# Constant set-up moved from Pool to the vector engine, and the waits ahead of some Pool and vector instructions rearranged in the attention and ternary FFN kernel

A Trainium2 kernel in raw Bass, reviewed for correctness before it was run.

## The reference

~~~python
import numpy as np
import jax
import jax.numpy as jnp
def _softmax(x, axis=-1):
    return jax.nn.softmax(x, axis=axis)
def _gelu(x):
    return jax.nn.gelu(x, approximate=True)
def _silu(x):
    return jax.nn.silu(x)
def _sigmoid(x):
    return jax.nn.sigmoid(x)
def _layernorm(x, axis=-1, eps=1e-05):
    m = jnp.mean(x, axis=axis, keepdims=True)
    v = jnp.var(x, axis=axis, keepdims=True)
    return (x - m) / jnp.sqrt(v + eps)
def _scatter_add(tgt, idx, src, axis=0):
    return tgt.at[idx].add(src)
def _segment_sum(src, seg, n):
    return jax.ops.segment_sum(src, seg, n)
kernel_name = 'mk_prb_d1_jaxref_r8_a59249'
def setup_inputs(seed: int=0):
    np.random.seed(seed)
    _w = jnp.asarray
    def _L0_attn_setup():
        import jax, jax.numpy as jnp
        import numpy as np
        B, S, HID = (2, 256, 128)
        H, DH = (16, 64)
        RAMP = 32
        NEG = -1000000000.0
        def _split_heads(x):
            b, s, _ = x.shape
            return x.reshape(b, s, H, DH).transpose(0, 2, 1, 3)
        key = jax.random.key(seed)
        ks = jax.random.split(key, 6)
        sc = 1.0 / np.sqrt(HID)
        return {'query': jax.random.normal(ks[0], (B, S, HID), dtype=jnp.float32), 'Wq': jax.random.normal(ks[1], (HID, H * DH), dtype=jnp.float32) * sc, 'Wk': jax.random.normal(ks[2], (HID, H * DH), dtype=jnp.float32) * sc, 'Wv': jax.random.normal(ks[3], (HID, H * DH), dtype=jnp.float32) * sc, 'Wo': jax.random.normal(ks[4], (H * DH, HID), dtype=jnp.float32) * sc, 'span_val': jax.random.uniform(ks[5], (1, H, 1, 1), dtype=jnp.float32, minval=0.0, maxval=0.2)}
    _L0_attn_in = _L0_attn_setup()
    def _L0_ffn_setup():
        import jax, jax.numpy as jnp
        import numpy as np
        B, S, D_IN, D_OUT = (16, 512, 128, 128)
        ACT_BITS = 8
        QB = float(2 ** (ACT_BITS - 1) - 1)
        key = jax.random.key(seed)
        k1, k2, k3 = jax.random.split(key, 3)
        x = jax.random.normal(k1, (B, S, D_IN), dtype=jnp.float32)
        ternary_weight = jax.random.randint(k2, (D_OUT, D_IN), 0, 3, dtype=jnp.int32)
        bias = jax.random.normal(k3, (D_OUT,), dtype=jnp.float32)
        act_scale = (jnp.max(jnp.abs(x)) / QB).astype(jnp.float32)
        return {'x': x, 'ternary_weight': ternary_weight, 'bias': bias, 'act_scale': act_scale}
    _L0_ffn_in = _L0_ffn_setup()
    _d = {'L0_attn_query': _L0_attn_in['query'], 'L0_attn_Wq': _L0_attn_in['Wq'], 'L0_attn_Wk': _L0_attn_in['Wk'], 'L0_attn_Wv': _L0_attn_in['Wv'], 'L0_attn_Wo': _L0_attn_in['Wo'], 'L0_attn_span_val': _L0_attn_in['span_val'], 'L0_ffn_ternary_weight': _L0_ffn_in['ternary_weight'], 'L0_ffn_bias': _L0_ffn_in['bias'], 'L0_ffn_act_scale': _L0_ffn_in['act_scale']}
    _x0 = _d['L0_attn_query']
    _d['L0_attn_query'] = jax.random.normal(jax.random.fold_in(jax.random.key(seed), 1), (4, 1024, 128), dtype=_x0.dtype)
    del _x0
    return _d
def reference(L0_attn_query, L0_attn_Wq, L0_attn_Wk, L0_attn_Wv, L0_attn_Wo, L0_attn_span_val, L0_ffn_ternary_weight, L0_ffn_bias, L0_ffn_act_scale):
    def _L0_attn_ref(query, Wq, Wk, Wv, Wo, span_val):
        import jax, jax.numpy as jnp
        import numpy as np
        B, S, HID = (2, 256, 128)
        H, DH = (16, 64)
        RAMP = 32
        NEG = -1000000000.0
        def _split_heads(x):
            b, s, _ = x.shape
            return x.reshape(b, s, H, DH).transpose(0, 2, 1, 3)
        q = _split_heads(query @ Wq)
        k = _split_heads(query @ Wk)
        v = _split_heads(query @ Wv)
        w = jnp.einsum('bhqd,bhkd->bhqk', q, k) / DH
        s = q.shape[2]
        causal = jnp.triu(jnp.full((s, s), NEG, dtype=w.dtype), k=1)
        w = w + causal[None, None]
        w = jax.nn.softmax(w, axis=-1)
        attn_span = jnp.float32(s)
        tmpl = jnp.arange(s, dtype=jnp.float32).reshape(1, 1, 1, s)
        mask = jnp.clip((tmpl + span_val * attn_span) / (RAMP + 1), 0.0, 1.0)
        w = w * mask
        w = w / (jnp.sum(w, axis=-1, keepdims=True) + 1e-08)
        out = jnp.einsum('bhqk,bhkd->bhqd', w, v)
        out = out.transpose(0, 2, 1, 3).reshape(out.shape[0], s, H * DH)
        return out @ Wo
    def _L0_ffn_ref(x, ternary_weight, bias, act_scale):
        import jax, jax.numpy as jnp
        import numpy as np
        B, S, D_IN, D_OUT = (16, 512, 128, 128)
        ACT_BITS = 8
        QB = float(2 ** (ACT_BITS - 1) - 1)
        scale = jnp.maximum(act_scale, 1e-05)
        x_int = jnp.clip(jnp.round(x / scale), -QB, QB)
        x_dq = jnp.nan_to_num(x_int * scale, nan=0.0, posinf=10000.0, neginf=-10000.0)
        w = ternary_weight.astype(jnp.float32) - 1.0
        return jnp.einsum('bsi,oi->bso', x_dq, w) + bias
    x = L0_attn_query
    xn = _layernorm(x, axis=-1)
    x = x + _L0_attn_ref(xn, L0_attn_Wq, L0_attn_Wk, L0_attn_Wv, L0_attn_Wo, L0_attn_span_val) + _L0_ffn_ref(xn, L0_ffn_ternary_weight, L0_ffn_bias, L0_ffn_act_scale)
    return x
_drawn_inputs = setup_inputs
def setup_inputs(seed=0):
    import zlib
    import numpy as np
    out = dict(_drawn_inputs(seed))
    spreads = {}
    factors = {'L0_attn_Wq': 8.0, 'L0_attn_Wk': 8.0, 'L0_attn_span_val': 64.0}
    for name, (base, spread) in spreads.items():
        noise = np.random.default_rng([zlib.crc32(name.encode()), seed]).standard_normal(out[name].shape)
        drawn = base * np.exp(spread * noise) if base else spread * noise
        out[name] = jnp.asarray(drawn.astype(out[name].dtype))
    for name, factor in factors.items():
        out[name] = (out[name] * factor).astype(out[name].dtype)
    return out
~~~

## The kernel before

This version failed with a data race:

~~~text
RaceCondition: Serialization hazard (Pool instruction with Q7 core 4 writing SBUF partitions 64-79 then Pool instruction with Q7 core 0 writing SBUF partitions 64-79): the earlier instruction is Pool instruction #10 and engine Pool is only synchronized with Pool instructions through #4 when the current instruction issues; two Q7 cores both reading, or both writing, the same 16 SBUF partitions at the same time can corrupt data and hang the Pool engine (seen on trn2 hardware). Make the Pool engine wait for the earlier instruction's completion before it issues the current one.
Earlier instruction:
I-206 :  PL Memset out=[dt.float32@big_set+128:[[256, 128], [1, 128]]] mode=Const constant=3323740160  update:S[consts_done]++1
Current instruction:
I-207 :  PL Memset out=[dt.float32@k2n_00_set+65536:[[1024, 1], [1, 1024]]] mode=Const constant=3212836864  update:S[consts_done]++1
~~~

~~~python
from contextlib import ExitStack
import concourse.bass as bass
from concourse import mybir
ALU = mybir.AluOpType
ACT = mybir.ActivationFunctionType
AX = mybir.AxisListType.X
F32 = mybir.dt.float32
F32R = mybir.dt.float32r
BF16 = mybir.dt.bfloat16
I32 = mybir.dt.int32
U32 = mybir.dt.uint32
P = 128
HALF = 512
RAMP = 32
EPS_LN = 1e-5
EPS_SUM = 1e-8
ACT_QB = 127.0
ROUND = 12582912.0
FLT_MAX = 3.4028234663852886e38
MASKED = -1e30
MAX_UNITS = (
    [(0, 0, 128, (0, 1)), (1, 0, 256, (0, 1))]
    + [(j, 0, 128 * (j + 1), (h,)) for j in (2, 3) for h in (0, 1)]
    + [(j, 0, 512, (h,)) for j in (4, 5, 6, 7) for h in (0, 1)]
    + [(4, 512, 128, (0, 1)), (5, 512, 256, (0, 1))]
    + [(j, 512, 128 * (j - 3), (h,)) for j in (6, 7) for h in (0, 1)]
)
M = [f"M{n}" for n in range(len(MAX_UNITS))]
SLOTS = [
    ["Q0", "K0"],
    ["D1p"],
    M[0:3],
    ["Y1p"] + M[3:6],
    ["Q1", "K1"],
    M[6:8],
    ["D0", M[8]],
    M[9:12],
    ["F"] + M[12:16],
    M[16:20],
    ["T"],
    ["Y0", "V0", "V1"],
]
OF_PAIR_BEFORE = ("D1p", "Y1p")
OF_THIS_PAIR = ("D0", "Y0", "F")
def slots_of(first, last):
    return [
        [u for u in slot if not (first and u in OF_PAIR_BEFORE)
         and not (last and u not in OF_THIS_PAIR + OF_PAIR_BEFORE)]
        for slot in SLOTS
    ]
def flat(slots):
    return [u for slot in slots for u in slot]
TURNS = [f"X{n}" for n in range(8)]
PREP0 = [u for u in flat(SLOTS) if u not in OF_THIS_PAIR + OF_PAIR_BEFORE]
PROLOGUE = TURNS + PREP0 + ["W"]
STEADY = flat(slots_of(False, False))
FIRST = flat(slots_of(True, False))
LAST = flat(slots_of(False, True))
def ring_index(i, name, n_pairs):
    if isinstance(i, int) and i == 0:
        return len(PROLOGUE) + FIRST.index(name)
    before = len(PROLOGUE) + len(FIRST) - len(STEADY)
    if isinstance(i, int) and i == n_pairs - 1:
        return before + len(STEADY) * i + LAST.index(name)
    return i * len(STEADY) + (before + STEADY.index(name))
def attention_ffn(nc, x_dram, wq_dram, wk_dram, wv_dram, wo_dram, span_dram, tern_dram, bias_dram,
                  scale_dram, out_dram):
    B, S, D = x_dram.shape
    H = span_dram.shape[1]
    DH = wq_dram.shape[1] // H
    NPB = H // 2
    NP = B * NPB
    KB = S // P
    HB = HALF // P
    NB = B * KB
    TILES = [(0, kb) for kb in range(HB)] + [(1, kb) for kb in range(KB)]
    NT = len(TILES)
    NDIAG = sum(kb >= HB * c for c, kb in TILES)
    assert D == P and DH == 64 and S == 2 * HALF and NT == 12 and KB == 8 and NB == NP
    def first_col(t):
        c, kb = TILES[t]
        return max(0, kb - HB * c) * P
    def is_diag(t):
        c, kb = TILES[t]
        return kb >= HB * c
    diag_upto = [sum(is_diag(u) for u in range(t + 1)) for t in range(NT)]
    ctx = ExitStack()
    with ctx:
        def sb(name, shape, dt=F32):
            return ctx.enter_context(nc.sbuf_tensor(name, shape, dt))
        def sem(name):
            return ctx.enter_context(nc.semaphore(name))
        x_sb = sb("x_sb", [P, NB, D])
        xn_sb = sb("xn_sb", [P, NB, D])
        xnT = sb("xnT", [P, NB * P])
        xT_cur = sb("xT_cur", [P, S])
        wq_cur = sb("wq_cur", [P, P])
        wk_cur = sb("wk_cur", [P, P])
        wv_cur = sb("wv_cur", [P, P])
        wo_cur = sb("wo_cur", [P, P])
        q12 = [[sb(f"q12_{p}{h}", [P, S], F32R) for h in range(2)] for p in range(2)]
        q1m = [[sb(f"q1m_{p}{h}", [DH + 1, S], F32R) for h in range(2)] for p in range(2)]
        k11 = [[sb(f"k11_{p}{h}", [P, S], F32R) for h in range(2)] for p in range(2)]
        k2n = [[sb(f"k2n_{p}{h}", [DH + 1, S], F32R) for h in range(2)] for p in range(2)]
        v_sb = [sb(f"v_{p}", [P, KB, 2, DH]) for p in range(2)]
        NPROB = 4
        prob = [sb(f"prob_{n}", [P, 2, HALF]) for n in range(NPROB)]
        psumd = [sb(f"psumd_{c}", [P, 2, HALF]) for c in range(2)]
        rden = sb("rden", [P, HALF])
        o_sb = [sb(f"o_{c}", [P, HALF]) for c in range(2)]
        rowmax = [sb(f"rowmax_{p}", [P, 2, KB]) for p in range(2)]
        rowmax2 = [sb(f"rowmax2_{p}", [P, 2, HB]) for p in range(2)]
        maxrow = sb("maxrow", [2 * KB, P], F32R)
        tab_cur = [sb(f"tab_{p}", [P, 2, KB, 2]) for p in range(2)]
        ident = sb("ident", [P, P])
        ident_b = sb("ident_b", [P, P], BF16)
        causal_b = sb("causal_b", [P, P], BF16)
        ones = sb("ones", [P, DH])
        key_no = sb("key_no", [P, KB])
        span_b = sb("span_b", [P, H])
        mask = sb("mask", [P, NPB, KB, 2])
        wrec = sb("wrec", [P, NPB, KB, 2])
        wgt = sb("wgt", [P, NPB, KB, 2])
        table = sb("table", [P, NPB, 2, KB, 2])
        tern_i = sb("tern_i", [P, P], I32)
        tern = sb("tern", [P, P])
        ternT = sb("ternT", [P, P])
        bias_b = sb("bias_b", [P, P])
        scale_b = sb("scale_b", [P, 1])
        sc = sb("sc", [P, 8])
        fq = sb("fq", [P, P])
        over = sb("over", [P, 2, P], U32)
        big = sb("big", [P, 2, P])
        stats = sb("stats", [P, NB, 6])
        mv = sb("mv", [P, NB, 2])
        vpe = sb("vpe", [P, NB])
        std = sb("std", [P, NB])
        rstd = sb("rstd", [P, NB])
        tmp = sb("tmp", [P, NB])
        scores = ctx.enter_context(nc.psum_tensor("scores", [P, 2, 2, HALF], F32))
        ring = ctx.enter_context(nc.psum_tensor("ring", [P, 2, HALF], F32))
        pv = ctx.enter_context(nc.psum_tensor("pv", [P, 2, HALF], F32))
        x_landed = [sem(f"x_landed{b}") for b in range(B)]
        small_landed = sem("small_landed")
        wqkv_landed = sem("wqkv_landed")
        xT_landed = sem("xT_landed")
        wo_landed = sem("wo_landed")
        maxrow_landed = sem("maxrow_landed")
        out_stored = sem("out_stored")
        consts_done = sem("consts_done")
        pool_step = sem("pool_step")
        bias_added = sem("bias_added")
        tab_done = sem("tab_done")
        sel_done = sem("sel_done")
        acc_done = sem("acc_done")
        var_done = sem("var_done")
        std_done = sem("std_done")
        wgt_done = sem("wgt_done")
        ln_done = sem("ln_done")
        xn_done = sem("xn_done")
        dve_step = sem("dve_step")
        table_done = sem("table_done")
        tern_done = sem("tern_done")
        fq_step = sem("fq_step")
        scores_ready = sem("scores_ready")
        exp_done = sem("exp_done")
        pv_done = sem("pv_done")
        norm_done = sem("norm_done")
        hi_done = sem("hi_done")
        unit_ready = sem("unit_ready")
        unit_free = sem("unit_free")
        max_done = sem("max_done")
        block = ctx.enter_context(nc.Block())
        NCONST = 11
        FQ_STEPS = 7
        XT_READY = 2
        def prologue_index(name):
            return PROLOGUE.index(name)
        def prep_index(i, name):
            if isinstance(i, int) and i == 0:
                return prologue_index(name)
            return ring_index(i - 1, name, NP)
        @block.sync
        def _(sp):
            for b in range(B):
                sp.dma_start(x_sb[:, b * KB:(b + 1) * KB, :],
                             x_dram[b, :, :].rearrange("(n p) d -> p n d", p=P)).then_inc(x_landed[b], 16)
            def load_qkv(i):
                hp = i % NPB
                b = i // NPB
                for w, dst in ((wq_dram, wq_cur), (wk_dram, wk_cur), (wv_dram, wv_cur)):
                    sp.dma_start(dst[:, :], w[:, bass.ds(hp * P, P)]).then_inc(wqkv_landed, 16)
                sp.dma_start(xT_cur[:, :], xnT[:, bass.ds(b * S, S)]).then_inc(xT_landed, 16)
            def load_wo(i):
                sp.dma_start(wo_cur[:, :], wo_dram[bass.ds((i % NPB) * P, P), :]).then_inc(wo_landed, 16)
            def place_maxrow(i, p):
                sp.wait_ge(unit_free, prep_index(i, "T") + 1)
                for h in range(2):
                    sp.dma_start(q1m[p][h][DH:DH + 1, :].bitcast(F32),
                                 maxrow[h * KB:(h + 1) * KB, :].bitcast(F32)).then_inc(maxrow_landed, 16)
            sp.wait_ge(unit_free, XT_READY)
            load_qkv(0)
            load_wo(0)
            place_maxrow(0, 0)
            sp.wait_ge(unit_ready, prologue_index("V1") + 1)
            sp.wait_ge(unit_free, len(TURNS))
            load_qkv(1)
            place_maxrow(1, 1)
            sp.wait_ge(unit_ready, ring_index(0, "V1", NP) + 1)
            load_qkv(2)
            def pair(i, p, last=False):
                sp.wait_ge(unit_ready, ring_index(i, "Y1p", NP) + 1)
                load_wo(i)
                if not last:
                    place_maxrow(i + 1, 1 - p)
                    sp.wait_ge(unit_ready, ring_index(i, "V1", NP) + 1)
                    load_qkv(i + 2)
            with sp.Fori(0, (NP - 2) // 2 - 1) as j:
                pair(2 * j + 1, 1)
                pair(2 * j + 2, 0)
            pair(NP - 3, 1)
            pair_i = NP - 2
            sp.wait_ge(unit_ready, ring_index(pair_i, "Y1p", NP) + 1)
            load_wo(pair_i)
            place_maxrow(NP - 1, 1)
            pair(NP - 1, 1, last=True)
            sp.wait_ge(unit_free, ring_index(NP - 1, "Y0", NP) + 3)
            for b in range(B):
                sp.dma_start(out_dram[b, :, :].rearrange("(n p) d -> p n d", p=P),
                             x_sb[:, b * KB:(b + 1) * KB, :]).then_inc(out_stored, 16)
            sp.wait_ge(out_stored, 16 * B)
        @block.gpsimd
        def _(pool):
            g = nc.gpsimd
            g.memset(ident[:, :], 0.0).then_inc(pool_step, 1)
            g.memset(ident_b[:, :], 0.0).then_inc(pool_step, 1)
            g.memset(causal_b[:, :], 0.0).then_inc(pool_step, 1)
            g.memset(ones[:, :], 1.0).then_inc(consts_done, 1)
            g.memset(big[:, 0, :], 1e4).then_inc(consts_done, 1)
            g.memset(big[:, 1, :], -1e4).then_inc(consts_done, 1)
            for p in range(2):
                for h in range(2):
                    g.memset(k2n[p][h][DH:DH + 1, :].bitcast(F32), -1.0).then_inc(consts_done, 1)
            g.iota(key_no[:, :], [[P, KB]], base=0, channel_multiplier=1,
                   allow_small_or_imprecise_dtypes=True).then_inc(consts_done, 1)
            pool.wait_ge(pool_step, 3)
            g.affine_select(out=ident[:, :], in_=ident[:, :], compare_op=ALU.not_equal, fill=1.0,
                            base=0, pattern=[[-1, P]], channel_multiplier=1).then_inc(consts_done, 1)
            g.affine_select(out=ident_b[:, :], in_=ident_b[:, :], compare_op=ALU.not_equal, fill=1.0,
                            base=0, pattern=[[-1, P]], channel_multiplier=1).then_inc(consts_done, 1)
            g.affine_select(out=causal_b[:, :], in_=causal_b[:, :], compare_op=ALU.is_ge, fill=MASKED,
                            base=0, pattern=[[-1, P]], channel_multiplier=1).then_inc(consts_done, 1)
            pool.wait_ge(xn_done, NB)
            pool.wait_ge(small_landed, 64)
            g.tensor_tensor(x_sb[:, :, :], x_sb[:, :, :], bias_b[:, :].unsqueeze(1).to_broadcast([P, NB, P]),
                            ALU.add).then_inc(bias_added, 1)
            def pair_table(i, p):
                g.tensor_copy(tab_cur[p][:, :, :, :],
                              table[:, bass.ds(i % NPB, 1), :, :, :].rearrange("p o a k h -> p (o a) k h")
                              ).then_inc(tab_done, 1)
            pool.wait_ge(table_done, 1)
            pair_table(0, 0)
            def pair(i, p, last=False):
                if not last:
                    pair_table(i + 1, 1 - p)
                for t in range(NT):
                    c, kb = TILES[t]
                    lo = first_col(t)
                    pr = prob[t % NPROB]
                    if is_diag(t):
                        pool.wait_ge(table_done, 1)
                    pool.wait_ge(exp_done, i * NT + (t + 1))
                    if is_diag(t):
                        d = pr[:, :, lo:lo + P]
                        g.affine_select(out=d, in_=d, compare_op=ALU.is_ge, fill=0.0, base=0,
                                        pattern=[[0, 2], [1, P]], channel_multiplier=-1).then_inc(sel_done, 1)
                        if t == 0:
                            pool.wait_ge(table_done, 1)
                        pool.wait_ge(sel_done, i * NDIAG + diag_upto[t])
                    acc = psumd[c]
                    if kb == 0:
                        if not (isinstance(i, int) and i == 0):
                            pool.wait_ge(unit_ready, (ring_index(i - 1, "D0", NP) if c == 0
                                                      else ring_index(i, "D1p", NP)) + 1)
                        if c == 0:
                            g.tensor_scalar(acc[:, :, 0:P], pr[:, :, 0:P], 1.0, None, ALU.mult)
                    elif kb == 1:
                        g.tensor_tensor(acc[:, :, lo:HALF], prob[(t - 1) % NPROB][:, :, lo:HALF],
                                        pr[:, :, lo:HALF], ALU.add).then_inc(acc_done, 2)
                    else:
                        pool.wait_ge(acc_done, i * NT + t)
                        g.tensor_tensor(acc[:, :, lo:HALF], acc[:, :, lo:HALF], pr[:, :, lo:HALF],
                                        ALU.add).then_inc(acc_done, 1)
            pair(0, 0)
            with pool.Fori(0, (NP - 2) // 2) as j:
                pair(2 * j + 1, 1)
                pair(2 * j + 2, 0)
            pair(NP - 1, 1, last=True)
        @block.scalar
        def _(act):
            a = nc.scalar
            for dst, src in ((span_b[:, :], span_dram.rearrange("a h b c -> (a b c) h").to_broadcast([P, H])),
                             (bias_b[:, :], bias_dram.unsqueeze(0).to_broadcast([P, P])),
                             (scale_b[:, :], scale_dram.to_broadcast([P, 1])),
                             (tern_i[:, :], tern_dram[:, :])):
                act.dma_start(dst, src).then_inc(small_landed, 16)
            act.wait_ge(var_done, 1)
            a.activation(std[:, :], vpe[:, :], ACT.Sqrt).then_inc(std_done, 1)
            act.wait_ge(wgt_done, 1)
            a.activation(table[:, :, 0, :, :], wgt[:, :, :, :], ACT.Ln).then_inc(ln_done, 1)
            def exps(i, p, t):
                lo = first_col(t)
                act.wait_ge(scores_ready, i * NT + (t + 1))
                if not (isinstance(i, int) and i == 0 and t < NPROB):
                    act.wait_ge(pv_done, i * NT + (t - NPROB + 1))
                    act.wait_ge(acc_done, i * NT + (t - NPROB + 1))
                if t == 0:
                    act.wait_ge(tab_done, i + 1)
                kb = TILES[t][1]
                for h in range(2):
                    last = a.activation(prob[t % NPROB][:, h, lo:HALF], scores[:, t % 2, h, lo:HALF],
                                        ACT.Exp, bias=tab_cur[p][:, 0, kb, h:h + 1], scale=1.0 / DH)
                last.then_inc(exp_done, 1)
            def high_parts(i, p, name):
                act.wait_ge(unit_ready, prep_index(i, name) + 1)
                r = prep_parity[name]
                cols = slice(int(name[1]) * HALF, (int(name[1]) + 1) * HALF)
                for h in range(2):
                    src = ring[h * DH:(h + 1) * DH, r, :]
                    if name[0] == "Q":
                        a.activation(q1m[p][h][0:DH, cols], src, ACT.Copy)
                        last = a.activation(q12[p][h][0:DH, cols], src, ACT.Copy)
                    else:
                        a.activation(k11[p][h][0:DH, cols], src, ACT.Copy)
                        last = a.activation(k11[p][h][DH:P, cols], src, ACT.Copy)
                last.then_inc(hi_done, 1)
            prep_parity = {u: prologue_index(u) % 2 for u in PREP0}
            for u in PREP0:
                if u[0] in "QK":
                    high_parts(0, 0, u)
            def pair(i, p, first=False, last=False):
                slots = slots_of(first, last)
                order = flat(slots)
                base = len(PROLOGUE) if first else len(PROLOGUE) + len(FIRST) - len(STEADY)
                prep_parity.update({u: (base + n) % 2 for n, u in enumerate(order)})
                exps(i, p, 0)
                for s in range(NT):
                    if s + 1 < NT:
                        exps(i, p, s + 1)
                    for u in slots[s]:
                        if u[0] in "QK":
                            high_parts(i + 1, 1 - p, u)
            pair(0, 0, first=True)
            with act.Fori(0, (NP - 2) // 2) as j:
                pair(2 * j + 1, 1)
                pair(2 * j + 2, 0)
            pair(NP - 1, 1, last=True)
        @block.vector
        def _(dve):
            v = nc.vector
            steps = [0]
            def then(ins):
                steps[0] += 1
                ins.then_inc(dve_step, 1)
                dve.wait_ge(dve_step, steps[0])
            for b in range(B):
                dve.wait_ge(x_landed[b], 16)
                for n in range(b * KB, (b + 1) * KB):
                    last = v.bn_stats(stats[:, n, :], x_sb[:, n, :])
            then(last)
            for n in range(NB):
                last = v.bn_aggr(mv[:, n, :], stats[:, n, :])
            then(last)
            v.tensor_scalar(vpe[:, :], mv[:, :, 1], EPS_LN, None, ALU.add).then_inc(var_done, 1)
            dve.wait_ge(consts_done, NCONST)
            dve.wait_ge(small_landed, 64)
            then(v.tensor_scalar(span_b[:, :], span_b[:, :], float(S), None, ALU.mult))
            for h in range(H):
                last = v.tensor_scalar(mask[:, h // 2, :, h % 2], key_no[:, :], span_b[:, h:h + 1],
                                       1.0 / (RAMP + 1), ALU.add, ALU.mult)
            then(last)
            then(v.tensor_scalar(mask[:, :, :, :], mask[:, :, :, :], 0.0, 1.0, ALU.max, ALU.min))
            v.tensor_scalar(wgt[:, :, :, :], mask[:, :, :, :], EPS_SUM, None, ALU.add).then_inc(wgt_done, 1)
            dve.wait_ge(std_done, 1)
            then(v.reciprocal(rstd[:, :], std[:, :]))
            then(v.tensor_tensor(tmp[:, :], rstd[:, :], rstd[:, :], ALU.mult))
            then(v.tensor_tensor(tmp[:, :], tmp[:, :], vpe[:, :], ALU.mult))
            then(v.tensor_scalar(tmp[:, :], tmp[:, :], -0.5, 1.5, ALU.mult, ALU.add))
            then(v.tensor_tensor(rstd[:, :], rstd[:, :], tmp[:, :], ALU.mult))
            def normalise(b):
                for n in range(b * KB, (b + 1) * KB):
                    v.tensor_scalar(xn_sb[:, n, :], x_sb[:, n, :], mv[:, n, 0:1], rstd[:, n:n + 1],
                                    ALU.subtract, ALU.mult).then_inc(xn_done, 1)
            def turned(n):
                dve.wait_ge(unit_ready, n + 1)
                v.tensor_copy(xnT[:, n * HALF:(n + 1) * HALF], ring[:, n % 2, :]).then_inc(unit_free, 1)
            for b in range(B):
                normalise(b)
                if b == 0:
                    dve.wait_ge(wgt_done, 1)
                    then(v.reciprocal(wrec[:, :, :, :], wgt[:, :, :, :]))
                    dve.wait_ge(ln_done, 1)
                    v.tensor_tensor(table[:, :, 1, :, :], mask[:, :, :, :], wrec[:, :, :, :],
                                    ALU.mult).then_inc(table_done, 1)
                for n in (2 * b, 2 * b + 1):
                    turned(n)
            then(v.tensor_scalar(sc[:, 0:1], scale_b[:, :], 1e-5, None, ALU.max))
            v.memset(sc[:, 2:3], 0.0)
            v.memset(sc[:, 3:4], 1.0)
            then(v.tensor_scalar(sc[:, 4:5].bitcast(U32), scale_b[:, :], FLT_MAX, None, ALU.is_le))
            v.copy_predicated(sc[:, 2:3], sc[:, 4:5].bitcast(U32), sc[:, 0:1])
            then(v.copy_predicated(sc[:, 3:4], sc[:, 4:5].bitcast(U32), sc[:, 0:1]))
            then(v.reciprocal(sc[:, 5:6], sc[:, 3:4]))
            v.tensor_scalar(tern[:, :], tern_i[:, :], -1.0, None, ALU.add).then_inc(tern_done, 1)
            def fence(i, name):
                dve.wait_ge(unit_free, index(i, name) + 1)
            def index(i, name):
                return ring_index(i, name, NP)
            def low_parts(p, name, r):
                cols = slice(int(name[1]) * HALF, (int(name[1]) + 1) * HALF)
                for h in range(2):
                    src = ring[h * DH:(h + 1) * DH, r, :]
                    if name[0] == "Q":
                        last = v.tensor_tensor(q12[p][h][DH:P, cols], src,
                                               q1m[p][h][0:DH, cols].bitcast(F32), ALU.subtract)
                    else:
                        last = v.tensor_tensor(k2n[p][h][0:DH, cols], src,
                                               k11[p][h][0:DH, cols].bitcast(F32), ALU.subtract)
                last.then_inc(unit_free, 1)
            def prep_unit(i, p, name, r):
                if name[0] in "QK":
                    at = ["Q0", "K0", "Q1", "K1"].index(name)
                    dve.wait_ge(hi_done, i * 4 + (at + 1))
                    low_parts(p, name, r)
                    return
                dve.wait_ge(unit_ready, prep_index(i, name) + 1)
                if name[0] == "M":
                    j, k0, n, heads = MAX_UNITS[int(name[1:])]
                    dst = rowmax[p][:, :, j] if k0 == 0 else rowmax2[p][:, :, j - HB]
                    v.tensor_reduce(dst[:, heads[0]:heads[-1] + 1],
                                    ring[:, r, 0:n * len(heads)].rearrange("p (h k) -> p h k", k=n),
                                    axis=AX, op=ALU.max).then_inc(unit_free, 1)
                    if name == M[-1]:
                        fence_prep(i, name)
                        v.tensor_tensor(rowmax[p][:, :, HB:KB], rowmax[p][:, :, HB:KB],
                                        rowmax2[p][:, :, :], ALU.max).then_inc(max_done, 1)
                elif name == "T":
                    v.tensor_copy(maxrow[:, :], ring[0:2 * KB, r, 0:P]).then_inc(unit_free, 1)
                else:
                    if name == "V0":
                        dve.wait_ge(tab_done, i + 1)
                    b0 = HB * int(name[1])
                    v.tensor_tensor(v_sb[p][:, b0:b0 + HB, :, :],
                                    ring[:, r, :].rearrange("p (k h d) -> p k h d", k=HB, h=2),
                                    tab_cur[p][:, 1, b0:b0 + HB, :].unsqueeze(3).to_broadcast([P, HB, 2, DH]),
                                    ALU.mult).then_inc(unit_free, 1)
            def fence_prep(i, name):
                dve.wait_ge(unit_free, prep_index(i, name) + 1)
            for u in PREP0:
                prep_unit(0, 0, u, prologue_index(u) % 2)
            dve.wait_ge(unit_ready, prologue_index("W") + 1)
            v.tensor_copy(ternT[:, :], ring[:, prologue_index("W") % 2, 0:P]).then_inc(unit_free, 1)
            dve.wait_ge(bias_added, 1)
            def quantise(i):
                done = [0]
                def step(ins):
                    done[0] += 1
                    ins.then_inc(fq_step, 1)
                    if done[0] < FQ_STEPS:
                        if done[0] >= FQ_STEPS - 2:
                            dve.wait_ge(consts_done, NCONST)
                        dve.wait_ge(fq_step, i * FQ_STEPS + done[0])
                step(v.tensor_scalar(fq[:, :], xnT[:, bass.ds(i * P, P)], sc[:, 5:6], ACT_QB, ALU.mult, ALU.min))
                step(v.tensor_scalar(fq[:, :], fq[:, :], -ACT_QB, ROUND, ALU.max, ALU.add))
                step(v.tensor_scalar(fq[:, :], fq[:, :], -ROUND, sc[:, 2:3], ALU.add, ALU.mult))
                step(v.tensor_scalar(over[:, 0, :], fq[:, :], FLT_MAX, None, ALU.is_gt))
                step(v.tensor_scalar(over[:, 1, :], fq[:, :], -FLT_MAX, None, ALU.is_lt))
                step(v.copy_predicated(fq[:, :], over[:, 0, :], big[:, 0, :]))
                step(v.copy_predicated(fq[:, :], over[:, 1, :], big[:, 1, :]))
            def own_unit(i, name, r):
                dve.wait_ge(unit_ready, index(i, name) + 1)
                c = 0 if name.endswith("0") else 1
                own = i if c == 0 else i - 1
                if name[0] == "D":
                    v.reciprocal(rden[:, :], ring[:, r, :]).then_inc(unit_free, 1)
                    fence(i, name)
                    v.tensor_tensor(o_sb[c][:, :], pv[:, c, :], rden[:, :], ALU.mult).then_inc(norm_done, 1)
                elif name[0] == "Y":
                    rows = x_sb[:, bass.ds((own // NPB) * KB + c * HB, HB), :]
                    v.tensor_tensor(rows, rows, ring[:, r, :].rearrange("p (n d) -> p n d", n=HB),
                                    ALU.add).then_inc(unit_free, 1)
                else:
                    rows = x_sb[:, bass.ds(i, 1), :]
                    v.tensor_tensor(rows, rows, ring[:, r, 0:P].unsqueeze(1), ALU.add).then_inc(unit_free, 1)
            def pair(i, p, first=False, last=False):
                slots = slots_of(first, last)
                at = len(PROLOGUE) if first else len(PROLOGUE) + len(FIRST) - len(STEADY)
                for s in range(NT):
                    for u in slots[s]:
                        r = at % 2
                        at += 1
                        if u in OF_THIS_PAIR or u in OF_PAIR_BEFORE:
                            if u == "F":
                                quantise(i)
                            own_unit(i, u, r)
                        else:
                            prep_unit(i + 1, 1 - p, u, r)
                return at % 2
            pair(0, 0, first=True)
            with dve.Fori(0, (NP - 2) // 2) as j:
                pair(2 * j + 1, 1)
                pair(2 * j + 2, 0)
            r = pair(NP - 1, 1, last=True)
            tail = index(NP - 1, "Y0") + 1
            dve.wait_ge(unit_ready, tail + 1)
            v.reciprocal(rden[:, :], ring[:, r, :]).then_inc(unit_free, 1)
            dve.wait_ge(unit_free, tail + 1)
            v.tensor_tensor(o_sb[1][:, :], pv[:, 1, :], rden[:, :], ALU.mult).then_inc(norm_done, 1)
            dve.wait_ge(unit_ready, tail + 2)
            rows = x_sb[:, (B - 1) * KB + HB:NB, :]
            v.tensor_tensor(rows, rows, ring[:, 1 - r, :].rearrange("p (n d) -> p n d", n=HB),
                            ALU.add).then_inc(unit_free, 1)
        @block.tensor
        def _(pe):
            t_ = nc.tensor
            pe.wait_ge(consts_done, NCONST)
            def begin_unit(n, r):
                if not isinstance(n, int) or n >= 2:
                    pe.wait_ge(unit_free, n - 1)
            for n in range(len(TURNS)):
                begin_unit(n, n % 2)
                pe.wait_ge(xn_done, HB * (n + 1))
                for k in range(HB):
                    last = t_.transpose(ring[:, n % 2, k * P:(k + 1) * P], xn_sb[:, n * HB + k, :], ident[:, :])
                last.then_inc(unit_ready, 1)
            def prep_unit(i, p, name, n, r):
                begin_unit(n, r)
                if name == "Q0":
                    pe.wait_ge(wqkv_landed, (i + 1) * 48)
                    pe.wait_ge(xT_landed, (i + 1) * 16)
                if name[0] in "QK":
                    c = int(name[1])
                    w = wq_cur if name[0] == "Q" else wk_cur
                    last = t_.matmul(ring[:, r, :], w[:, :], xT_cur[:, c * HALF:(c + 1) * HALF],
                                     start=True, stop=True)
                elif name[0] == "V":
                    for k in range(HB):
                        kb = HB * int(name[1]) + k
                        last = t_.matmul(ring[:, r, k * P:(k + 1) * P], xT_cur[:, kb * P:(kb + 1) * P],
                                         wv_cur[:, :], start=True, stop=True)
                elif name[0] == "M":
                    need = {M[0]: "K0", M[6]: "Q1", M[14]: "K1"}.get(name)
                    if need:
                        pe.wait_ge(unit_free, prep_index(i, need) + 1)
                    j, k0, w, heads = MAX_UNITS[int(name[1:])]
                    for at, h in enumerate(heads):
                        out = ring[:, r, at * w:(at + 1) * w]
                        diag = k0 + w == (j + 1) * P
                        last = t_.matmul(out, q12[p][h][:, j * P:(j + 1) * P], k11[p][h][:, k0:k0 + w],
                                         start=True, stop=not diag)
                        if diag:
                            last = t_.matmul(ring[:, r, (at + 1) * w - P:(at + 1) * w], ident_b[:, :],
                                             causal_b[:, :], start=False, stop=True)
                else:
                    pe.wait_ge(max_done, i + 1)
                    last = t_.matmul(ring[0:2 * KB, r, 0:P], rowmax[p][:, :, :].rearrange("p h j -> p (h j)"),
                                     ident[:, :], start=True, stop=True)
                last.then_inc(unit_ready, 1)
            for u in PREP0:
                n = prologue_index(u)
                prep_unit(0, 0, u, n, n % 2)
            n = prologue_index("W")
            begin_unit(n, n % 2)
            pe.wait_ge(tern_done, 1)
            t_.transpose(ring[:, n % 2, 0:P], tern[:, :], ident[:, :]).then_inc(unit_ready, 1)
            def denominators(i, c, r):
                pe.wait_ge(acc_done, i * NT + (HB if c == 0 else NT))
                for h in range(2):
                    last = t_.matmul(ring[h * DH:(h + 1) * DH, r, :], ones[:, :], psumd[c][:, h, :],
                                     start=True, stop=True)
                last.then_inc(unit_ready, 1)
            def output_projection(i, c, r):
                pe.wait_ge(norm_done, i * 2 + (c + 1))
                pe.wait_ge(wo_landed, (i + 1) * 16)
                for k in range(HB):
                    last = t_.matmul(ring[:, r, k * P:(k + 1) * P], o_sb[c][:, k * P:(k + 1) * P],
                                     wo_cur[:, :], start=True, stop=True)
                last.then_inc(unit_ready, 1)
            def own_unit(i, name, n, r):
                begin_unit(n, r)
                if name == "D0":
                    denominators(i, 0, r)
                elif name == "D1p":
                    denominators(i - 1, 1, r)
                elif name == "Y0":
                    output_projection(i, 0, r)
                elif name == "Y1p":
                    output_projection(i - 1, 1, r)
                else:
                    pe.wait_ge(fq_step, (i + 1) * FQ_STEPS)
                    t_.matmul(ring[:, r, 0:P], fq[:, :], ternT[:, :], start=True, stop=True
                              ).then_inc(unit_ready, 1)
            def scores_of(i, p, t):
                c, kb = TILES[t]
                lo = first_col(t)
                cols = slice(c * HALF + lo, (c + 1) * HALF)
                if not (isinstance(i, int) and i == 0 and t < 2):
                    pe.wait_ge(exp_done, i * NT + (t - 1))
                if t == 0:
                    pe.wait_ge(maxrow_landed, (i + 1) * 32)
                for h in range(2):
                    out = scores[:, t % 2, h, lo:HALF]
                    keys = slice(kb * P, (kb + 1) * P)
                    t_.matmul(out, k11[p][h][:, keys], q12[p][h][:, cols], start=True, stop=False)
                    last = t_.matmul(out, k2n[p][h][:, keys], q1m[p][h][:, cols], start=False, stop=True)
                last.then_inc(scores_ready, 1)
            def pv_of(i, p, t):
                c, kb = TILES[t]
                lo = first_col(t)
                if is_diag(t):
                    pe.wait_ge(sel_done, i * NDIAG + diag_upto[t])
                else:
                    pe.wait_ge(exp_done, i * NT + (t + 1))
                if kb == 0 and not (isinstance(i, int) and i == 0):
                    pe.wait_ge(norm_done, i * 2 + (c - 1))
                if t == 0:
                    pe.wait_ge(unit_free, prep_index(i, "V1") + 1)
                for h in range(2):
                    last = t_.matmul(pv[h * DH:(h + 1) * DH, c, lo:HALF], v_sb[p][:, kb, h, :],
                                     prob[t % NPROB][:, h, lo:HALF], start=(kb == 0),
                                     stop=(kb == HB * (c + 1) - 1))
                last.then_inc(pv_done, 1)
            def pair(i, p, first=False, last=False):
                slots = slots_of(first, last)
                base = len(PROLOGUE) if first else len(PROLOGUE) + len(FIRST) - len(STEADY)
                at = 0
                scores_of(i, p, 0)
                for s in range(NT):
                    if s + 1 < NT:
                        scores_of(i, p, s + 1)
                    for u in slots[s]:
                        n = i * len(STEADY) + (base + at) if not first else base + at
                        r = (base + at) % 2
                        at += 1
                        if u in OF_THIS_PAIR or u in OF_PAIR_BEFORE:
                            own_unit(i, u, n, r)
                        else:
                            prep_unit(i + 1, 1 - p, u, n, r)
                    pv_of(i, p, s)
                return (base + at) % 2
            pair(0, 0, first=True)
            with pe.Fori(0, (NP - 2) // 2) as j:
                pair(2 * j + 1, 1)
                pair(2 * j + 2, 0)
            r = pair(NP - 1, 1, last=True)
            tail = ring_index(NP - 1, "Y0", NP) + 1
            begin_unit(tail, r)
            denominators(NP - 1, 1, r)
            begin_unit(tail + 1, 1 - r)
            output_projection(NP - 1, 1, 1 - r)
_INS = ["L0_attn_query", "L0_attn_Wq", "L0_attn_Wk", "L0_attn_Wv", "L0_attn_Wo", "L0_attn_span_val",
        "L0_ffn_ternary_weight", "L0_ffn_bias", "L0_ffn_act_scale"]
def kernel(**inputs):
    import concourse.bacc as bacc
    import numpy as np
    from concourse.bass_utils import run_bass_kernel_spmd
    nc = bacc.Bacc("TRN2", target_bir_lowering=False, num_devices=1)
    arrays, args = {}, []
    for name in _INS:
        a = np.ascontiguousarray(inputs[name])
        if a.ndim == 0:
            a = a.reshape(1, 1)
        arrays[f"in_{name}"] = a
        args.append(nc.dram_tensor(f"in_{name}", a.shape, mybir.dt.from_np(a.dtype), kind="ExternalInput").ap())
    shape = inputs["L0_attn_query"].shape
    args.append(nc.dram_tensor("out_0", shape, F32, kind="ExternalOutput").ap())
    attention_ffn(nc, *args)
    r = run_bass_kernel_spmd(nc, [arrays], core_ids=[0])
    return r.results[0]["out_0"]
~~~

## The change

The four rows of -1 in `k2n`, which subtract the row maximum inside the score matmul, are now written by the vector engine at its start, so no Pool instruction works on a single partition that begins at 64. Both engines now contribute to `consts_done`, which still has to reach `NCONST`. A helper, `wait_apart`, follows a wait with a standalone increment of a spare semaphore, so that the wait stays separate from the `affine_select`, `tensor_scalar` or `copy_predicated` behind it; it replaces the redundant waits on `table_done` and `consts_done`. The Pool wait that protects `psumd` moves to the head of its tile.

~~~diff
--- before.py
+++ after.py
@@ -169,12 +169,16 @@
         hi_done = sem("hi_done")
         unit_ready = sem("unit_ready")
         unit_free = sem("unit_free")
         max_done = sem("max_done")
+        apart = sem("apart")
         block = ctx.enter_context(nc.Block())
         NCONST = 11
         FQ_STEPS = 7
         XT_READY = 2
+        def wait_apart(engine, sem, value):
+            engine.wait_ge(sem, value)
+            engine.sem_inc(apart, 1)
         def prologue_index(name):
             return PROLOGUE.index(name)
         def prep_index(i, name):
             if isinstance(i, int) and i == 0:
@@ -237,11 +241,8 @@
             g.memset(causal_b[:, :], 0.0).then_inc(pool_step, 1)
             g.memset(ones[:, :], 1.0).then_inc(consts_done, 1)
             g.memset(big[:, 0, :], 1e4).then_inc(consts_done, 1)
             g.memset(big[:, 1, :], -1e4).then_inc(consts_done, 1)
-            for p in range(2):
-                for h in range(2):
-                    g.memset(k2n[p][h][DH:DH + 1, :].bitcast(F32), -1.0).then_inc(consts_done, 1)
             g.iota(key_no[:, :], [[P, KB]], base=0, channel_multiplier=1,
                    allow_small_or_imprecise_dtypes=True).then_inc(consts_done, 1)
             pool.wait_ge(pool_step, 3)
             g.affine_select(out=ident[:, :], in_=ident[:, :], compare_op=ALU.not_equal, fill=1.0,
@@ -266,23 +267,25 @@
                 for t in range(NT):
                     c, kb = TILES[t]
                     lo = first_col(t)
                     pr = prob[t % NPROB]
+                    if kb == 0 and not (isinstance(i, int) and i == 0):
+                        pool.wait_ge(unit_ready, (ring_index(i - 1, "D0", NP) if c == 0
+                                                  else ring_index(i, "D1p", NP)) + 1)
                     if is_diag(t):
-                        pool.wait_ge(table_done, 1)
-                    pool.wait_ge(exp_done, i * NT + (t + 1))
+                        wait_apart(pool, exp_done, i * NT + (t + 1))
+                    else:
+                        pool.wait_ge(exp_done, i * NT + (t + 1))
                     if is_diag(t):
                         d = pr[:, :, lo:lo + P]
                         g.affine_select(out=d, in_=d, compare_op=ALU.is_ge, fill=0.0, base=0,
                                         pattern=[[0, 2], [1, P]], channel_multiplier=-1).then_inc(sel_done, 1)
                         if t == 0:
-                            pool.wait_ge(table_done, 1)
-                        pool.wait_ge(sel_done, i * NDIAG + diag_upto[t])
+                            wait_apart(pool, sel_done, i * NDIAG + 1)
+                        else:
+                            pool.wait_ge(sel_done, i * NDIAG + diag_upto[t])
                     acc = psumd[c]
                     if kb == 0:
-                        if not (isinstance(i, int) and i == 0):
-                            pool.wait_ge(unit_ready, (ring_index(i - 1, "D0", NP) if c == 0
-                                                      else ring_index(i, "D1p", NP)) + 1)
                         if c == 0:
                             g.tensor_scalar(acc[:, :, 0:P], pr[:, :, 0:P], 1.0, None, ALU.mult)
                     elif kb == 1:
                         g.tensor_tensor(acc[:, :, lo:HALF], prob[(t - 1) % NPROB][:, :, lo:HALF],
@@ -362,8 +365,11 @@
             def then(ins):
                 steps[0] += 1
                 ins.then_inc(dve_step, 1)
                 dve.wait_ge(dve_step, steps[0])
+            for p in range(2):
+                for h in range(2):
+                    v.memset(k2n[p][h][DH:DH + 1, :].bitcast(F32), -1.0).then_inc(consts_done, 1)
             for b in range(B):
                 dve.wait_ge(x_landed[b], 16)
                 for n in range(b * KB, (b + 1) * KB):
                     last = v.bn_stats(stats[:, n, :], x_sb[:, n, :])
@@ -465,11 +471,11 @@
                 done = [0]
                 def step(ins):
                     done[0] += 1
                     ins.then_inc(fq_step, 1)
-                    if done[0] < FQ_STEPS:
-                        if done[0] >= FQ_STEPS - 2:
-                            dve.wait_ge(consts_done, NCONST)
+                    if FQ_STEPS - 2 <= done[0] < FQ_STEPS:
+                        wait_apart(dve, fq_step, i * FQ_STEPS + done[0])
+                    elif done[0] < FQ_STEPS:
                         dve.wait_ge(fq_step, i * FQ_STEPS + done[0])
                 step(v.tensor_scalar(fq[:, :], xnT[:, bass.ds(i * P, P)], sc[:, 5:6], ACT_QB, ALU.mult, ALU.min))
                 step(v.tensor_scalar(fq[:, :], fq[:, :], -ACT_QB, ROUND, ALU.max, ALU.add))
                 step(v.tensor_scalar(fq[:, :], fq[:, :], -ROUND, sc[:, 2:3], ALU.add, ALU.mult))
~~~

## The check

The check is the build for the chip, then a run in the instruction-level simulator with its race detector on. The run must end, and the outputs must be finite and agree with the reference within bounds. The ways it can end:

A. it passes
B. a data race: two accesses to the same memory (SBUF, PSUM or DRAM) that nothing orders, a PSUM bank conflict among them
C. a semaphore race: a wait that different increments can meet, or an increment or clear that is not ordered with a wait and can change what the wait sees
D. deadlock or hang: instructions wait on each other for ever, whether the build finds the cycle, the simulator stops, or the run times out
E. NaN or inf turns up in an output or on the way
F. wrong values: finite, but they differ from the reference by more than the check allows
G. a read of memory that was never written or still holds another tile's data, or an access out of bounds
H. the build refuses the kernel: no space, an operand or instruction that the hardware rules do not allow, or a check of the builder such as low-precision accumulation
I. the chip stops the program with an error

## The review, before the run

**The reported hazard.** Core 0 ran a one-partition Pool memset at partition 64 while core 4 could still be writing partitions 64-79 for `big`. The remaining Pool operands (`ident`, `ident_b`, `causal_b`, `ones`, `big`, `key_no`, `x_sb`, `tab_cur`, `prob`, `psumd`) all start at partition 0 and span 128. Each core therefore keeps its own 16 partitions. The same clash cannot recur elsewhere.

**`consts_done`.** Pool gives `ones` 1, `big` 2, `iota` 1 and three `affine_select`, so 7. The vector engine gives 4. The sum is 11 = `NCONST`, and every wait asks for all 11, so no subset can meet it. The vector memsets precede any vector wait, and Pool's constants wait only on `pool_step`, so there is no cycle. PE reads `k2n` row 64 after `pe.wait_ge(consts_done, NCONST)`. `low_parts` writes rows 0-63 only.

**`apart`.** Pool adds 8 diagonal increments plus one per pair, 9 × 32 = 288. The vector engine adds 2 × 32 = 64. Nothing waits on it, so it cannot be a semaphore race. The real wait still precedes the guarded instruction in the same in-order stream.

**Dropped waits.** `big` is covered by the vector engine's earlier `consts_done` wait. `table_done` was already awaited before `pair_table(0, 0)`. In `quantise`, steps 5 and 6 still wait for `i * FQ_STEPS + done[0]`, so `over` and `fq` are complete before each `copy_predicated`.

**Moved `unit_ready` wait.**
- At t = 0 Pool waits for D0 of pair i-1. That unit needs `acc_done` (i-1)·12+4, which Pool has already produced.
- At t = 4 it waits for D1p of pair i. That needs `acc_done` i·12, and D1p sits in PE slot 1, behind only tiles 0-2 of scores and `pv_of` tile 0.
- Neither wait closes a cycle, and both still precede the overwrite of `psumd`.
- For j = 0 the symbolic `ring_index(2*j, "D0")` is right: `FIRST` lacks D1p and Y1p, and the -2 in `before` cancels the +2 in `STEADY.index`.

**`acc_done` and `prob`.** Tile 1 adds 2, tiles 2-3 bring 4, tile 5 adds 2 and tiles 6-11 bring 12. ACT reuses `prob[0]` at t = 4 after `acc_done` ≥ 1, which is first met when tile 1 completes. Tile 1 is the last Pool reader, and `pv_done` covers PE. The `sel_done` value at t = 0 is `i * NDIAG + 1`, equal to `diag_upto[0]`.

**PSUM.** `scores` takes 4 banks, `ring` 2 and `pv` 2, making 8. `begin_unit` waits `unit_free` ≥ n-1 before reusing a ring bank. The vector engine reads a Q or K bank only after `hi_done`, so ACT and DVE do not share it. `pv` bank 0 waits `norm_done` 2i-1 and bank 1 waits 2i, matching the D0, D1p order. The total of 64 meets the tail.

**DMA buffers.** `load_qkv(i+2)` follows V1 of pair i's slots. `load_wo(i)` follows Y1p. `maxrow` is rewritten only after PE has passed `maxrow_landed`. The sync loop covers pairs 1-28, with 29, 30 and 31 by hand, so all 32 loads are issued.

**Uninitialised reads.** `prob` is read only from `lo`. `psumd[0]` gets columns 0-127 from `tensor_scalar` and the rest from tile 1; `psumd[1]` is filled at tile 5.

**Numerics.** The denominator Σp(mask+1e-8) and the value factor mask/(mask+1e-8) reproduce the reference. Score spread is about 8, so unselected diagonal entries should stay below the overflow of exp. A reciprocal in place of a division can flip a rounding by one step, and only at ties.

**Least trusted.** `engine.sem_inc(apart, 1)` is new here, both as a builder call and as something that must survive nop-fusion. The logged run also stopped early, so the steady loop rests on this trace alone. The vector memset at partition 64 is ordinary: the partition is quadrant-aligned and the `bitcast(F32)` is the one Pool used.

A 0.76, B 0.08, C 0.03, D 0.03, E 0.01, F 0.02, G 0.01, H 0.05, I 0.01

Forecast: A

## The result

The version passed the check.

## Why

**The Pool clash.** The version before stopped at I-206, a Pool memset of `big` over 128 partitions, followed by I-207, a Pool memset of one row of `k2n` at partition 64. The message has core 4 and then core 0 writing partitions 64-79. The change removes `g.memset(k2n[p][h][DH:DH + 1, :].bitcast(F32), -1.0)` from Pool and gives the vector engine the same four writes. Every Pool operand that is left starts at partition 0 and spans 128, so consecutive Pool instructions give each core the same block. Leaving one of the four memsets on Pool behind `big` without a wait would have kept the pattern that was reported.

**The count of `consts_done`.** Pool now gives `ones` 1, `big` 2, `iota` 1 and three `affine_select`, which is 7, and the vector engine gives 4. The sum is `NCONST = 11`, and every wait asks for all 11, so the order in which the two engines finish does not matter. The four memsets stand at the head of the vector stream, ahead of `dve.wait_ge(consts_done, NCONST)`. Had they stood behind that line, the count would have stopped at 7, with the vector engine holding the missing four and PE waiting as well.

**The moved wait on `unit_ready`.**
- At t = 0 Pool waits for D0 of pair i-1. PE issues D0 after `acc_done` reaches (i-1)·12 + 4, and when Pool reaches this wait it has issued all of pair i-1.
- At t = 4 Pool waits for D1p of pair i. PE issues it in slot 1 after `acc_done` i·12. Ahead of it stand scores 0-2, the units Q0 and K0, and `pv_of` tile 0. Of Pool's work in pair i these need only the select at t = 0.
- The first write of `psumd[0]` is the `tensor_scalar` at t = 0 and that of `psumd[1]` is at t = 5, so both stay behind their waits.
- Waiting for D0 of the same pair at t = 0 would have deadlocked, because D0 needs sums that Pool produces later.

**Waits replaced by `wait_apart`.** The helper keeps the true condition: `engine.wait_ge(sem, value)` comes first and the increment of `apart` follows. `sel_done` at t = 0 asks for `i * NDIAG + 1`, as before, because `diag_upto[0]` is 1. In `quantise`, steps 5 and 6 still wait for `i * FQ_STEPS + done[0]`. The dropped waits on `table_done` and `consts_done` had already been met earlier in the same streams.

**The spare semaphore.** `apart` ends at 9·32 + 2·32 = 352, with two engines adding to it. Nothing waits on it, so the unordered increments are harmless. A wait on it could have been met by either engine.

**What stays open.** The earlier run ended among the constants, so this pass is the first shown for the loops. Moving the memsets and rearranging the waits came together. No run of a version with only the memsets moved is shown, so whether the wait changes were needed is unknown. Nothing printed shows what `sem_inc` becomes in the instruction stream.

## On a chip

The pass shows ordering and values in the simulator's model. On a chip `Exp`, `Ln` and `Sqrt` come from spline tables, and the Trainium skill, in "ScalarE: Activation LUTs", reports `exp` measured off by up to 165 ULP for inputs in [1, 2); whether the simulator reproduces those tables is not shown, so accuracy on silicon was not tested here.

## The review in hindsight

The forecast was right. The deciding step was the check of all remaining Pool operands: they "all start at partition 0 and span 128". That turns the removal of one reported pair into the removal of the whole pattern. The list left out `bias_b` and `table`, which Pool also reads and which have the same span. The second was the recount, 7 from Pool and 4 from the vector engine, together with the place of the memsets ahead of the first vector wait, which closes the deadlock that a shared count invites.

The moved `unit_ready` wait was also traced to its producer in code order at both t = 0 and t = 4, including the symbolic `ring_index` at j = 0. The trace at t = 4 left out the units Q0 and K0, which also stand ahead of D1p but need nothing from Pool's pair i.

The place it trusted least, `engine.sem_inc(apart, 1)`, was accepted by the builder and did no harm in the run. Its separating effect remains unseen.

The remark that unselected diagonal entries "should stay below the overflow of exp" was an estimate from a spread of about 8. The pass supports it for the inputs used, not in general.

## What to carry to other kernels

When a Pool instruction covers only some partitions, compare its cores and 16-partition blocks with those of the Pool instructions in front of it and behind it. Program order on Pool does not order the cores against each other, as the Trainium skill's "GPSIMD Engine Reference" also states. When set-up work moves to another engine, recount the shared semaphore per engine and check that each increment stands ahead of that engine's own wait for the total. When a wait moves earlier in a stream, find its producer and confirm that the producer needs nothing from behind the new place.
